# A change to a kernel

A Trainium2 kernel in Tile for eight cores. Each change is traced through the code before it is run; then its result is given, and at the end why.

## The inputs

From the reference program:

~~~python
kernel_name = 'mk_sandwich_d1_jaxref_r4_3895c6'
_drawn_inputs = setup_float32
def setup_float32(seed: int=0):
    np.random.seed(seed)
    _w = jnp.asarray
    def _L0_attn_setup():
        import jax, jax.numpy as jnp
        import numpy as np
        import math
        B, S, D = (4, 512, 256)
        H = 16
        HD = D // H
        DL = 64
        LAMBDA_DECAY = 0.01
        key = jax.random.key(0)
        ks = jax.random.split(key, 8)
        sc = lambda fan_in: 1.0 / math.sqrt(fan_in)
        return {'x': jax.random.normal(ks[0], (B, S, D), dtype=jnp.float32), 'W_q': jax.random.normal(ks[1], (D, D), dtype=jnp.float32) * sc(D), 'W_k': jax.random.normal(ks[2], (D, D), dtype=jnp.float32) * sc(D), 'W_v': jax.random.normal(ks[3], (D, D), dtype=jnp.float32) * sc(D), 'W_o': jax.random.normal(ks[4], (D, D), dtype=jnp.float32) * sc(D), 'W_down_kv': jax.random.normal(ks[5], (D, DL), dtype=jnp.float32) * sc(D), 'W_up_k': jax.random.normal(ks[6], (DL, D), dtype=jnp.float32) * sc(DL), 'W_up_v': jax.random.normal(ks[7], (DL, D), dtype=jnp.float32) * sc(DL)}
    _L0_attn_in = _L0_attn_setup()
    def _L0_ffn_setup():
        import jax, jax.numpy as jnp
        import numpy as np
        HIDDEN = 256
        N_ROUTED = 16
        N_SHARED = 2
        TOP_K = 2
        MID_R = HIDDEN // 4
        MID_S = HIDDEN // 2
        key = jax.random.key(0)
        ks = jax.random.split(key, 8)
        s = 0.02
        return {'x': jax.random.normal(ks[0], (2, 256, HIDDEN), dtype=jnp.float32), 'router_w': jax.random.normal(ks[1], (HIDDEN, N_ROUTED), dtype=jnp.float32) * s, 'wg_r': jax.random.normal(ks[2], (N_ROUTED, HIDDEN, MID_R), dtype=jnp.float32) * s, 'wu_r': jax.random.normal(ks[3], (N_ROUTED, HIDDEN, MID_R), dtype=jnp.float32) * s, 'wd_r': jax.random.normal(ks[4], (N_ROUTED, MID_R, HIDDEN), dtype=jnp.float32) * s, 'wg_s': jax.random.normal(ks[5], (N_SHARED, HIDDEN, MID_S), dtype=jnp.float32) * s, 'wu_s': jax.random.normal(ks[6], (N_SHARED, HIDDEN, MID_S), dtype=jnp.float32) * s, 'wd_s': jax.random.normal(ks[7], (N_SHARED, MID_S, HIDDEN), dtype=jnp.float32) * s}
    _L0_ffn_in = _L0_ffn_setup()
    _d = {'L0_attn_x': _L0_attn_in['x'], 'L0_attn_W_q': _L0_attn_in['W_q'], 'L0_attn_W_k': _L0_attn_in['W_k'], 'L0_attn_W_v': _L0_attn_in['W_v'], 'L0_attn_W_o': _L0_attn_in['W_o'], 'L0_attn_W_down_kv': _L0_attn_in['W_down_kv'], 'L0_attn_W_up_k': _L0_attn_in['W_up_k'], 'L0_attn_W_up_v': _L0_attn_in['W_up_v'], 'L0_ffn_router_w': _L0_ffn_in['router_w'], 'L0_ffn_wg_r': _L0_ffn_in['wg_r'], 'L0_ffn_wu_r': _L0_ffn_in['wu_r'], 'L0_ffn_wd_r': _L0_ffn_in['wd_r'], 'L0_ffn_wg_s': _L0_ffn_in['wg_s'], 'L0_ffn_wu_s': _L0_ffn_in['wu_s'], 'L0_ffn_wd_s': _L0_ffn_in['wd_s']}
    _x0 = _d['L0_attn_x']
    _d['L0_attn_x'] = jax.random.normal(jax.random.fold_in(jax.random.key(0), 1), (2, 2048, 256), dtype=_x0.dtype)
    del _x0
    return _d
def setup_float32(seed=0):
    import zlib
    import numpy as np
    out = dict(_drawn_inputs(seed))
    spreads = {}
    factors = {}
    for name, (base, spread) in spreads.items():
        noise = np.random.default_rng([zlib.crc32(name.encode()), seed]).standard_normal(out[name].shape)
        drawn = base * np.exp(spread * noise) if base else spread * noise
        out[name] = jnp.asarray(drawn.astype(out[name].dtype))
    for name, factor in factors.items():
        out[name] = (out[name] * factor).astype(out[name].dtype)
    return out
def setup_inputs():
    return {k: jnp.asarray(v).astype(jnp.bfloat16) for k, v in setup_float32(0).items()}
~~~

## The kernel

This version passes the check below. Lines that stand in the diff are not repeated here, as marked.

~~~python
# ... lines 1 to 4 stand in the diff
F32 = mybir.dt.float32
BF = mybir.dt.bfloat16
U32 = mybir.dt.uint32
ALU = mybir.AluOpType
ACTF = mybir.ActivationFunctionType
# ... lines 10 to 16 stand in the diff
    t = np.zeros((4, 128, 12), np.float32)
    dead = (0.0, -200.0)
    for c in range(4):
        for p in range(128):
            before = p % 32 < 16
            lq = math.log(1.0 / 16.0)
            pairs = [
                (-LAM, lq) if before else (LAM, -LAM * 511 + lq),
                (LAM, 0.0) if before else dead,
                dead if before else (-LAM, LAM * 511),
            ]
            for r in (1, 2, 3):
                if c + r < 4:
                    pairs.append(dead if before else (-LAM, -LAM * (512 * r - 511)))
                else:
                    pairs.append((LAM, -LAM * 512 * (4 - r)) if before else dead)
            t[c, p] = np.array(pairs, np.float32).ravel()
# ... lines 34 to 46 stand in the diff
    for m in range(8):
# ... lines 48 to 59 stand in the diff
        xs = [W([128, 4, 256], BF, f"x{r}") for r in range(4)]
        pid = nc.sync.partition_id()
        def load_x(r):
            nc.sync.dma_start(
                out=xs[r][:],
                in_=x[0, bass.ds(((pid + r) % 4) * 512, 512), :].rearrange("(a p) d -> p a d", p=128),
            )
        wk = W([128, 2, 256], BF, "wk")
        wv = W([128, 2, 256], BF, "wv")
        wq = W([128, 2, 256], BF, "wq")
        wd = W([128, 2, 64], BF, "wd")
# ... lines 71 to 102 stand in the diff
                    out=dst[:, k, 0:1024].rearrange("p (e m) -> p e m", m=64),
                    in_=ins[r_][:, k * 128 : (k + 1) * 128, :].rearrange("e p m -> p e m"),
                )
                nc.sync.dma_start(
# ... lines 107 to 152 stand in the diff
            return ap.rearrange("p (h d) -> p h d", d=16).unsqueeze(2).to_broadcast([p, n, 2, 16])
        def stats(blocks, n, name):
            st = sb.tile([128, n, 6], F32, name=name + "st", tag=f"st{n}")
            mv = sb.tile([128, n, 2], F32, name=name + "mv", tag=f"mv{n}", bufs=4)
            for i in range(n):
                nc.vector.bn_stats(st[:, i, :], blocks[i])
                nc.vector.bn_aggr(mv[:, i, :], st[:, i, :])
            ve = sb.tile([128, n], F32, name=name + "ve", tag=f"ve{n}")
            nc.vector.tensor_scalar(ve[:], mv[:, :, 1], EPS, None, op0=ALU.add)
            rs = sb.tile([128, n], F32, name=name + "rs", tag=f"rs{n}", bufs=4)
# ... lines 163 to 191 stand in the diff
                )
            if r == 0:
                nc.vector.tensor_tensor(kp[:, g, :], p, fac[1][:], op=ALU.mult)
                nc.vector.tensor_tensor(km[:, g, :], p, fac[2][:], op=ALU.mult)
# ... lines 196 to 209 stand in the diff
                        p[:, (a % 2) * 256 : (a % 2) * 256 + 256],
                        lhsT=xnT[r][:, k, a * 128 : (a + 1) * 128],
                        rhs=wcv[:, k, :],
                        start=k == 0,
                        stop=k == 1,
                    )
            nc.vector.tensor_copy(
# ... lines 217 to 400 stand in the diff
                            stop=k == 1,
                        )
                th = sb.tile([128, 512], F32, name="th", tag="th")
# ... lines 404 to 508 stand in the diff
~~~

## The check

Each version is built for the chip and then run in the instruction-level simulator with its race detector on. The run must end, and the outputs must be finite and agree with the reference within bounds. A version can fail by a data race, a semaphore race, a deadlock, NaN or inf, wrong values, a read of memory that it has not written, or a refusal by the build. The simulator fills memory that was never written with NaN and refuses most reads of bytes that still belong to an earlier tile. Tile gives a tile its slot at its first write; tiles of one tag take their slots in the order in which the code first writes them, while other ready work may be reordered; a deadlock over slots is found when the kernel is built.

## Change 1, to the kernel above

~~~diff
--- before.py
+++ after.py
@@ -1,4 +1,6 @@
 import math
+from contextlib import ExitStack
+import ml_dtypes
 import numpy as np
 import concourse.bass as bass
 from concourse import mybir
@@ -10,7 +12,6 @@
 AX = mybir.AxisListType
 LAM = 0.01
 EPS = 1e-5
-PIECES = [(0, 384), (384, 128)]
 def input_shard_spec():
     return {"L0_attn_x": ("core_a", None, None)}
 def _tables():
@@ -34,13 +35,12 @@
     return t
 def kernel(tc, ins, outs):
     nc = tc.nc
-    np_bf = mybir.dt.np(BF) if hasattr(mybir.dt, "np") else None
-    import ml_dtypes
     np_bf = ml_dtypes.bfloat16
     x = ins["L0_attn_x"]
     out = outs[0]
     tab_d = nc.inline_tensor(_tables(), name="facs")
     ident_d = nc.inline_tensor(np.eye(128).astype(np_bf), name="ident_bf")
+    identf_d = nc.inline_tensor(np.eye(128).astype(np.float32), name="ident_f32")
     jj, ii = np.meshgrid(np.arange(128), np.arange(128), indexing="ij")
     dm_d = nc.inline_tensor(np.exp(-2 * LAM * np.maximum(jj - ii, 0)).astype(np.float32), name="dmat")
     sel = np.zeros((16, 8, 128), np.float32)
@@ -48,12 +48,10 @@
         sel[2 * m, m, :64] = 1
         sel[2 * m + 1, m, 64:] = 1
     sel_d = nc.inline_tensor(sel.reshape(16, 1024).astype(np_bf), name="selmat")
-    from contextlib import ExitStack
     with ExitStack() as es:
         wp = es.enter_context(tc.sbuf_pool(name="wp", bufs=1))
         sb = es.enter_context(tc.sbuf_pool(name="sb", bufs=2))
         pp = es.enter_context(tc.sbuf_pool(name="pp", bufs=6))
-        ps = es.enter_context(tc.psum_pool(name="ps", bufs=2))
         pm = es.enter_context(tc.psum_pool(name="pm", bufs=1))
         def W(shape, dt, name):
             return wp.tile(shape, dt, name=name)
@@ -71,32 +69,33 @@
         wuk = W([64, 256], BF, "wuk")
         wuv = W([64, 256], BF, "wuv")
         ident = W([128, 128], BF, "ident")
+        identf = W([128, 128], F32, "identf")
         tab = W([128, 12], F32, "tab")
-        dm = W([128, 128], F32, "dm")
+        dm = W([128, 1, 128], F32, "dm")
         load_x(0)
-        nc.scalar.dma_start(out=ident[:], in_=ident_d[:, :])
         nc.scalar.dma_start(out=wk[:], in_=ins["L0_attn_W_k"][:, :].rearrange("(k p) d -> p k d", p=128))
         nc.scalar.dma_start(out=wv[:], in_=ins["L0_attn_W_v"][:, :].rearrange("(k p) d -> p k d", p=128))
+        nc.gpsimd.dma_start(out=ident[:], in_=ident_d[:, :])
         nc.scalar.dma_start(out=wd[:], in_=ins["L0_attn_W_down_kv"][:, :].rearrange("(k p) d -> p k d", p=128))
         nc.sync.dma_start(
             out=tab[:], in_=tab_d[bass.ds(pid % 4, 1), :, :].rearrange("a p f -> p (a f)")
         )
+        nc.scalar.dma_start(out=wq[:], in_=ins["L0_attn_W_q"][:, :].rearrange("(k p) d -> p k d", p=128))
         nc.sync.dma_start(out=wuk[:], in_=ins["L0_attn_W_up_k"][:, :])
-        nc.sync.dma_start(out=wq[:], in_=ins["L0_attn_W_q"][:, :].rearrange("(k p) d -> p k d", p=128))
         nc.sync.dma_start(out=wuv[:], in_=ins["L0_attn_W_up_v"][:, :])
         load_x(1)
+        nc.sync.dma_start(out=dm[:, 0, :], in_=dm_d[:, :])
         load_x(2)
         load_x(3)
-        nc.sync.dma_start(out=dm[:], in_=dm_d[:, :])
-        wo = W([128, 4, 256], BF, "wo")
-        nc.gpsimd.memset(wo[:], 0.0)
-        wo_src = ins["L0_attn_W_o"][:, :].rearrange("(g h d) n -> h d g n", g=4, h=4)
-        for h in range(4):
-            nc.gpsimd.dma_start(out=wo[32 * h : 32 * h + 16, :, :], in_=wo_src[h])
+        wo = W([128, 2, 256], BF, "wo")
         rw = W([128, 2, 16], BF, "rw")
-        nc.sync.dma_start(out=rw[:], in_=ins["L0_ffn_router_w"][:, :].rearrange("(k p) e -> p k e", p=128))
         wg = W([128, 2, 1280], BF, "wg")
         wu = W([128, 2, 1280], BF, "wu")
+        wdn = W([128, 10, 256], BF, "wdn")
+        selt = W([16, 1024], BF, "selt")
+        nc.sync.dma_start(out=identf[:], in_=identf_d[:, :])
+        nc.sync.dma_start(out=wo[:], in_=ins["L0_attn_W_o"][:, :].rearrange("(k p) n -> p k n", p=128))
+        nc.sync.dma_start(out=rw[:], in_=ins["L0_ffn_router_w"][:, :].rearrange("(k p) e -> p k e", p=128))
         for dst, r_, s_ in ((wg, "L0_ffn_wg_r", "L0_ffn_wg_s"), (wu, "L0_ffn_wu_r", "L0_ffn_wu_s")):
             for k in range(2):
                 nc.sync.dma_start(
@@ -107,46 +106,33 @@
                     out=dst[:, k, 1024:1280].rearrange("p (e m) -> p e m", m=128),
                     in_=ins[s_][:, k * 128 : (k + 1) * 128, :].rearrange("e p m -> p e m"),
                 )
-        wdn = W([128, 10, 256], BF, "wdn")
         nc.sync.dma_start(
             out=wdn[:, 0:8, :],
             in_=ins["L0_ffn_wd_r"][:, :, :].rearrange("e m d -> (e m) d").rearrange("(t p) d -> p t d", p=128),
         )
         nc.sync.dma_start(out=wdn[:, 8:10, :], in_=ins["L0_ffn_wd_s"][:, :, :].rearrange("n p d -> p n d"))
-        selt = W([16, 1024], BF, "selt")
         nc.sync.dma_start(out=selt[:], in_=sel_d[:, :])
+        mhalf = W([128, 4], F32, "mhalf")
+        nc.vector.memset(mhalf[:], -0.5)
         io512 = W([128, 512], F32, "io512")
         nc.gpsimd.iota(io512[:], pattern=[[1, 512]], base=0, channel_multiplier=0, allow_small_or_imprecise_dtypes=True)
-        io16 = W([128, 16], F32, "io16")
-        nc.gpsimd.iota(io16[:], pattern=[[1, 16]], base=0, channel_multiplier=0, allow_small_or_imprecise_dtypes=True)
-        mhalf = W([128, 4], F32, "mhalf")
-        nc.gpsimd.memset(mhalf[:], -0.5)
+        io16 = io512[:, 0:16]
         fac = [W([128, 512], F32, f"fac{i}") for i in range(6)]
         def make_fac(i):
             nc.scalar.activation(
                 fac[i][:], io512[:], ACTF.Exp, bias=tab[:, 2 * i + 1 : 2 * i + 2], scale=tab[:, 2 * i : 2 * i + 1]
             )
         vs = W([128, 16, 16, 32], BF, "vs")
-        nc.gpsimd.memset(vs[:, 0:4, :, 16:32], 1.0)
-        nc.gpsimd.memset(vs[:, 4:16, :, 16:32], 1.0)
         qs = W([128, 4, 512], BF, "qs")
         kp = W([128, 4, 512], BF, "kp")
         km = W([128, 4, 512], BF, "km")
         ko = W([128, 4, 3, 512], BF, "ko")
-        class Banks:
-            def __init__(self, big):
-                self.big, self.t, self.i = big, None, 3
-            def get(self, dt=F32):
-                n = 512 if dt == F32 else 1024
-                if not self.big:
-                    return pm.tile([128, n], dt, name="m", tag="m")[:]
-                if dt != F32:
-                    return ps.tile([128, 3 * n], dt, name="sbf", tag="s")[:, 0:n]
-                if self.i == 3:
-                    self.t, self.i = ps.tile([128, 3, 512], F32, name="s", tag="s"), 0
-                self.i += 1
-                return self.t[:, self.i - 1, :]
-        misc, big = Banks(False), Banks(True)
+        def misc(dt=F32):
+            return pm.tile([128, 512 if dt == F32 else 1024], dt, name="m", tag="m")[:]
+        def banks(pool):
+            def get(dt=F32):
+                return pool.tile([128, 512 if dt == F32 else 1024], dt, name="w", tag="w")[:]
+            return get
         def dup(ap):
             p = ap.shape[0]
             n = ap.shape[1] // 16
@@ -163,29 +149,31 @@
             nc.gpsimd.tensor_tensor(rs[:], ve[:], mhalf[:, 0:n], op=ALU.pow)
             return mv, rs
         xnT = [None] * 4
-        def prep_x(r, bk, act):
+        def prep_x(r, bk, first):
             mv, rs = stats([xs[r][:, a, :] for a in range(4)], 4, "x")
             xn = sb.tile([128, 4, 256], BF, name="xn", tag="xn")
             for a in range(4):
-                nc.vector.tensor_scalar(
+                eng = nc.vector if first and a % 2 == 0 else nc.gpsimd
+                eng.tensor_scalar(
                     xn[:, a, :], xs[r][:, a, :], mv[:, a, 0:1], rs[:, a : a + 1], op0=ALU.subtract, op1=ALU.mult
                 )
             t = W([128, 2, 512], BF, f"xnT{r}")
-            p = bk.get(BF)
+            p = bk(BF)
             for k in range(2):
                 for a in range(4):
                     nc.tensor.transpose(
                         p[:, k * 512 + a * 128 : k * 512 + (a + 1) * 128], xn[:, a, k * 128 : (k + 1) * 128], ident[:]
                     )
-            if act:
-                nc.scalar.copy(t[:].rearrange("p k n -> p (k n)"), p)
-            else:
-                nc.vector.tensor_copy(t[:].rearrange("p k n -> p (k n)"), p)
+                if first and k == 0:
+                    nc.scalar.copy(t[:, k, :], p[:, k * 512 : (k + 1) * 512])
+                else:
+                    nc.vector.tensor_copy(t[:, k, :], p[:, k * 512 : (k + 1) * 512])
             xnT[r] = t
         wck = W([128, 2, 512], BF, "wck")
         wcv = W([128, 2, 256], BF, "wcv")
+        wqd = W([128, 2, 512], BF, "wqd")
         def prep_k(r, g, bk):
-            p = bk.get()
+            p = bk()
             for k in range(2):
                 nc.tensor.matmul(
                     p, lhsT=wck[:, k, g * 128 : (g + 1) * 128], rhs=xnT[r][:, k, :], start=k == 0, stop=k == 1
@@ -196,14 +184,14 @@
             else:
                 nc.vector.tensor_tensor(ko[:, g, r - 1, :], p, fac[2 + r][:], op=ALU.mult)
         def prep_q(g, bk):
-            p = bk.get()
+            p = bk()
             for k in range(2):
                 nc.tensor.matmul(
                     p, lhsT=wqd[:, k, g * 128 : (g + 1) * 128], rhs=xnT[0][:, k, :], start=k == 0, stop=k == 1
                 )
             nc.vector.tensor_tensor(qs[:, g, :], p, fac[0][:], op=ALU.mult)
         def prep_v(r, a2, bk):
-            p = bk.get()
+            p = bk()
             for a in (2 * a2, 2 * a2 + 1):
                 for k in range(2):
                     nc.tensor.matmul(
@@ -217,184 +205,170 @@
                 vs[:, 4 * r + 2 * a2 : 4 * r + 2 * a2 + 2, :, 0:16],
                 p.rearrange("p (a h d) -> p a h d", a=2, d=16),
             )
-        def prep_w():
+        def prep_w(bk):
             wkvT = W([128, 2, 256], BF, "wkvT")
-            p = misc.get()
+            p = bk()
             for dt_ in range(2):
                 for k in range(2):
                     o = p[:, dt_ * 256 + k * 128 : dt_ * 256 + (k + 1) * 128]
                     nc.tensor.matmul(o, lhsT=wk[:, k, dt_ * 128 : (dt_ + 1) * 128], rhs=ident[:], start=True, stop=False)
                     nc.tensor.matmul(o, lhsT=wv[:, k, dt_ * 128 : (dt_ + 1) * 128], rhs=ident[:], start=False, stop=True)
-            nc.vector.tensor_copy(wkvT[:].rearrange("p a b -> p (a b)"), p)
+            nc.scalar.copy(wkvT[:].rearrange("p a b -> p (a b)"), p)
             wcT = W([64, 256], BF, "wcT")
-            p = misc.get()
+            p = bk()
             for dt_ in range(2):
                 nc.tensor.matmul(p[0:64, 0:256], lhsT=wd[:, dt_, :], rhs=wkvT[:, dt_, :], start=dt_ == 0, stop=dt_ == 1)
-            nc.vector.tensor_copy(wcT[:], p[0:64, 0:256])
-            for k in range(2):
-                p = big.get()
+            nc.scalar.copy(wcT[:], p[0:64, 0:256])
+            for k in range(2):
+                p = bk()
                 nc.tensor.matmul(p, lhsT=wcT[:, k * 128 : (k + 1) * 128], rhs=dup(wuk[:]), start=True, stop=True)
                 nc.scalar.copy(wck[:, k, :], p)
-            p = big.get()
+            p = bk()
             for k in range(2):
                 nc.tensor.matmul(
                     p[:, k * 256 : (k + 1) * 256], lhsT=wcT[:, k * 128 : (k + 1) * 128], rhs=wuv[:], start=True, stop=True
                 )
-            nc.vector.tensor_copy(wcv[:].rearrange("p k n -> p (k n)"), p)
-        un = W([128, 4, 512], BF, "un")
-        shuf = [16] * 16 + [16] * 16
-        def attention(q0, n):
-            kpb = 512 // n if 512 % n == 0 else 1
-            seq = [(g, kb0, h) for g in range(4) for kb0 in range(0, 16, kpb) for h in range(4)]
-            tiles = [seq[i : i + 3] for i in range(0, len(seq), 3)]
-            accs = {}
-            def qk(t):
-                s = ps.tile([128, 3, 512], F32, name="s", tag="s")
-                pt = pp.tile([128, 3, 512], BF, name="p", tag="p")
-                for i, (g, kb0, h) in enumerate(t):
+            nc.scalar.copy(wcv[:].rearrange("p k n -> p (k n)"), p)
+        order = []
+        for a in range(4):
+            if a < 3:
+                order += [(a, g, r, h) for r in range(4) for g in range(4) for h in range(4)]
+            else:
+                order += [(a, g, r, h) for g in range(4) for r in range(4) for h in range(4)]
+        tiles = [order[i : i + 3] for i in range(0, len(order), 3)]
+        accs = {}
+        def qk(ps, t):
+            s = ps.tile([128, 3, 512], F32, name="s", tag="s")
+            pt = pp.tile([128, 3, 512], BF, name="p", tag="p")
+            for kk in range(4):
+                for i, (a, g, r, h) in enumerate(t):
                     rows = slice(32 * h, 32 * h + 32)
-                    for kk in range(kpb):
-                        kb, c0 = kb0 + kk, kk * n
-                        if kb >= 4:
-                            nc.tensor.matmul(
-                                s[:, i, c0 : c0 + n],
-                                lhsT=ko[rows, g, kb // 4 - 1, (kb % 4) * 128 : (kb % 4 + 1) * 128],
-                                rhs=qs[rows, g, q0 : q0 + n],
-                                start=True,
-                                stop=True,
-                            )
-                        else:
-                            lo = min(max(kb * 128 - q0, 0), n)
-                            for src, a, b in ((km, 0, lo), (kp, lo, n)):
-                                if a < b:
-                                    nc.tensor.matmul(
-                                        s[:, i, c0 + a : c0 + b],
-                                        lhsT=src[rows, g, kb * 128 : (kb + 1) * 128],
-                                        rhs=qs[rows, g, q0 + a : q0 + b],
-                                        start=True,
-                                        stop=True,
-                                    )
-                            if lo < n and kb * 128 >= q0:
-                                nc.vector.tensor_tensor(
-                                    s[:, i, c0 + lo : c0 + lo + 128], s[:, i, c0 + lo : c0 + lo + 128], dm[:], op=ALU.mult
-                                )
-                w = kpb * n
-                nc.scalar.activation(pt[:, 0 : len(t), 0:w], s[:, 0 : len(t), 0:w], ACTF.Exp)
-                return pt
-            def pv(t, pt):
-                for i, (g, kb0, h) in enumerate(t):
-                    if (kb0, h) == (0, 0):
-                        accs[g] = pm.tile([128, 512], F32, name="acc", tag="acc")
-                    for kk in range(kpb):
-                        kb = kb0 + kk
-                        nc.tensor.matmul(
-                            accs[g][32 * h : 32 * h + 32, 0:n],
-                            lhsT=vs[:, kb, 4 * g + h, :],
-                            rhs=pt[:, i, kk * n : kk * n + n],
-                            start=kb == 0,
-                            stop=kb == 15,
-                            skip_group_check=True,
-                        )
-                    if kb0 + kpb == 16 and h == 3:
-                        a = accs[g]
-                        rc = sb.tile([128, 512], F32, name="rc", tag="rc")
-                        nc.vector.stream_shuffle(rc[:, 0:n], a[:, 0:n], shuf)
-                        rr = sb.tile([128, 512], F32, name="rr", tag="rr")
-                        nc.vector.reciprocal(rr[:, 0:n], rc[:, 0:n])
-                        nc.vector.tensor_tensor(un[:, g, q0 : q0 + n], a[:, 0:n], rr[:, 0:n], op=ALU.mult)
-            pend = []
-            for t in tiles:
-                pend.append((t, qk(t)))
-                if len(pend) > 2:
-                    pv(*pend.pop(0))
-                yield
-            while pend:
-                pv(*pend.pop(0))
-            yield
-        def post(q0, n, bk, pi):
-            nb = n // 128
-            b0 = q0 // 128
-            x1 = W([128, nb, 256], F32, f"x1_{pi}")
-            x2T = W([128, 2, n], BF, f"x2T_{pi}")
-            for b in range(nb):
-                y = bk.get()[:, 0:256]
-                for g in range(4):
+                    cols = slice(kk * 128, kk * 128 + 128)
+                    if r == 0:
+                        kt = (kp if kk <= a else km)[rows, g, cols]
+                    else:
+                        kt = ko[rows, g, r - 1, cols]
                     nc.tensor.matmul(
-                        y, lhsT=un[:, g, q0 + b * 128 : q0 + (b + 1) * 128], rhs=wo[:, g, :], start=g == 0, stop=g == 3
+                        s[:, i, cols], lhsT=kt, rhs=qs[rows, g, a * 128 : (a + 1) * 128], start=True, stop=True
                     )
-                ysb = sb.tile([128, 256], F32, name="ysb", tag="ysb")
-                nc.vector.tensor_copy(ysb[:], y)
-                mv, rs = stats([ysb[:]], 1, "y")
-                t0 = sb.tile([128, 256], F32, name="t0", tag="t0")
-                nc.vector.tensor_scalar(t0[:], ysb[:], mv[:, 0, 0:1], rs[:, 0:1], op0=ALU.subtract, op1=ALU.mult)
-                nc.vector.tensor_tensor(x1[:, b, :], t0[:], xs[0][:, b0 + b, :], op=ALU.add)
-                mv2, rs2 = stats([x1[:, b, :]], 1, "z")
-                x2 = sb.tile([128, 256], BF, name="x2", tag="x2")
-                nc.vector.tensor_scalar(x2[:], x1[:, b, :], mv2[:, 0, 0:1], rs2[:, 0:1], op0=ALU.subtract, op1=ALU.mult)
-                p = bk.get(BF)
-                for k in range(2):
-                    nc.tensor.transpose(p[:, k * 128 : (k + 1) * 128], x2[:, k * 128 : (k + 1) * 128], ident[:])
-                nc.vector.tensor_copy(
-                    x2T[:, :, b * 128 : (b + 1) * 128], p[:, 0:256].rearrange("p (k n) -> p k n", k=2)
-                )
-                yield
-            lp = bk.get()
-            for b in range(nb):
-                for k in range(2):
+            own = [i for i, (a, g, r, h) in enumerate(t) if r == 0]
+            while own:
+                n = sum(1 for i in own if t[i][0] == t[own[0]][0])
+                a, i = t[own[0]][0], own[0]
+                v = s[:, i : i + n, a * 128 : (a + 1) * 128]
+                nc.vector.tensor_tensor(v, v, dm[:].to_broadcast([128, n, 128]), op=ALU.mult)
+                own = own[n:]
+            nc.scalar.activation(pt[:, 0 : len(t), :], s[:, 0 : len(t), :], ACTF.Exp)
+            return pt
+        def pv(t, pt):
+            done = []
+            for i, (a, g, r, h) in enumerate(t):
+                if a not in accs:
+                    accs[a] = pm.tile([128, 512], F32, name="acc", tag="acc")
+                for kk in range(4):
                     nc.tensor.matmul(
-                        lp[:, b * 16 : (b + 1) * 16],
-                        lhsT=x2T[:, k, b * 128 : (b + 1) * 128],
-                        rhs=rw[:, k, :],
-                        start=k == 0,
-                        stop=k == 1,
+                        accs[a][32 * h : 32 * h + 32, g * 128 : (g + 1) * 128],
+                        lhsT=vs[:, 4 * r + kk, 4 * g + h, :],
+                        rhs=pt[:, i, kk * 128 : (kk + 1) * 128],
+                        start=(g, r, kk) == (0, 0, 0),
+                        stop=(r, kk) == (3, 3),
+                        skip_group_check=True,
                     )
-            lg = W([128, nb, 16], F32, f"lg_{pi}")
-            nc.vector.tensor_copy(lg[:].rearrange("p b e -> p (b e)"), lp[:, 0 : nb * 16])
-            mx = W([128, nb], F32, f"mx_{pi}")
-            nc.vector.reduce_max(mx[:], lg[:], axis=AX.X)
-            e = W([128, nb, 16], F32, f"e_{pi}")
-            nc.vector.tensor_tensor(e[:], lg[:], mx[:].unsqueeze(2).to_broadcast([128, nb, 16]), op=ALU.subtract)
+                if (r, h) == (3, 3):
+                    if a == 3:
+                        done.append((a, [g]))
+                    elif g == 3:
+                        done.append((a, [0, 1, 2, 3]))
+            return done
+        osb = {}
+        def norm(a, gs, bk):
+            if a not in osb:
+                osb[a] = W([128, 256], BF, f"o_{a}")
+            g0, n = gs[0], len(gs)
+            u = sb.tile([128, 512], F32, name="u", tag="u")
+            nc.vector.tensor_copy(u[:, 0 : n * 128], accs[a][:, g0 * 128 : (g0 + n) * 128])
+            p = bk()
+            for i in range(n):
+                nc.tensor.transpose(p[:, i * 128 : (i + 1) * 128], u[:, i * 128 : (i + 1) * 128], identf[:])
+            v = p[:, 0 : n * 128].rearrange("p (h d) -> p h d", d=32)
+            rc = sb.tile([128, 16], F32, name="rc", tag="rc")
+            nc.vector.reciprocal(rc[:, 0 : 4 * n], v[:, :, 16])
+            nc.vector.tensor_tensor(
+                osb[a][:, g0 * 64 : (g0 + n) * 64].rearrange("p (h d) -> p h d", d=16),
+                v[:, :, 0:16],
+                rc[:, 0 : 4 * n].unsqueeze(2).to_broadcast([128, 4 * n, 16]),
+                op=ALU.mult,
+            )
+        def post(a, bk, tail):
+            def T(shape, dt, name):
+                return W(shape, dt, f"{name}_{a}")
+            p = bk(BF)
+            for k in range(2):
+                nc.tensor.transpose(p[:, k * 128 : (k + 1) * 128], osb[a][:, k * 128 : (k + 1) * 128], ident[:])
+            oT = sb.tile([128, 2, 128], BF, name="oT", tag="oT")
+            nc.vector.tensor_copy(oT[:].rearrange("p k n -> p (k n)"), p[:, 0:256])
+            yield
+            y = bk()[:, 0:256]
+            for k in range(2):
+                nc.tensor.matmul(y, lhsT=oT[:, k, :], rhs=wo[:, k, :], start=k == 0, stop=k == 1)
+            mv, rs = stats([y], 1, "y")
+            t0 = sb.tile([128, 256], F32, name="t0", tag="t0")
+            nc.vector.tensor_scalar(t0[:], y, mv[:, 0, 0:1], rs[:, 0:1], op0=ALU.subtract, op1=ALU.mult)
+            add = nc.vector if tail else nc.gpsimd
+            x1 = T([128, 256], F32, "x1")
+            add.tensor_tensor(x1[:], t0[:], xs[0][:, a, :], op=ALU.add)
+            yield
+            mv, rs = stats([x1[:]], 1, "z")
+            x2 = sb.tile([128, 256], BF, name="x2", tag="x2")
+            nc.vector.tensor_scalar(x2[:], x1[:], mv[:, 0, 0:1], rs[:, 0:1], op0=ALU.subtract, op1=ALU.mult)
+            p = bk(BF)
+            for k in range(2):
+                nc.tensor.transpose(p[:, k * 128 : (k + 1) * 128], x2[:, k * 128 : (k + 1) * 128], ident[:])
+            x2T = T([128, 2, 128], BF, "x2T")
+            nc.vector.tensor_copy(x2T[:].rearrange("p k n -> p (k n)"), p[:, 0:256])
+            yield
+            lp = bk()[:, 0:16]
+            for k in range(2):
+                nc.tensor.matmul(lp, lhsT=x2T[:, k, :], rhs=rw[:, k, :], start=k == 0, stop=k == 1)
+            mx = T([128, 1], F32, "mx")
+            nc.vector.reduce_max(mx[:], lp, axis=AX.X)
+            e = T([128, 16], F32, "e")
+            nc.vector.tensor_scalar(e[:], lp, mx[:, 0:1], None, op0=ALU.subtract)
             nc.scalar.activation(e[:], e[:], ACTF.Exp)
-            sm = W([128, nb], F32, f"sm_{pi}")
+            top = T([128, 8], F32, "top")
+            idx = T([128, 8], U32, "idx")
+            nc.vector.max_with_indices(top[:], idx[:], e[:])
+            idf = T([128, 2], F32, "idf")
+            nc.vector.tensor_copy(idf[:], idx[:, 0:2])
+            sm = T([128, 1], F32, "sm")
             nc.vector.reduce_sum(sm[:], e[:], axis=AX.X)
-            top = W([128, nb, 8], F32, f"top_{pi}")
-            idx = W([128, nb, 8], U32, f"idx_{pi}")
-            for b in range(nb):
-                nc.vector.max_with_indices(top[:, b, :], idx[:, b, :], e[:, b, :])
-            idf = W([128, nb, 2], F32, f"idf_{pi}")
-            nc.vector.tensor_copy(idf[:], idx[:, :, 0:2])
-            den = W([128, nb], F32, f"den_{pi}")
-            nc.vector.reduce_sum(den[:], top[:, :, 0:2], axis=AX.X)
+            den = T([128, 1], F32, "den")
+            nc.vector.reduce_sum(den[:], top[:, 0:2], axis=AX.X)
             nc.vector.scalar_tensor_tensor(den[:], sm[:], 1e-9, den[:], op0=ALU.mult, op1=ALU.add)
-            nc.vector.tensor_scalar(den[:], den[:], 2.0, None, op0=ALU.mult)
             nc.vector.reciprocal(den[:], den[:])
-            wt = W([128, nb, 2], F32, f"wt_{pi}")
-            nc.vector.tensor_tensor(wt[:], top[:, :, 0:2], den[:].unsqueeze(2).to_broadcast([128, nb, 2]), op=ALU.mult)
-            cb = W([128, nb, 2, 16], BF, f"cb_{pi}")
-            comb = W([128, nb, 16], BF, f"comb_{pi}")
-            for b in range(nb):
-                for j in range(2):
-                    nc.vector.tensor_scalar(
-                        cb[:, b, j, :], io16[:], idf[:, b, j : j + 1], wt[:, b, j : j + 1], op0=ALU.is_equal, op1=ALU.mult
-                    )
-            nc.vector.tensor_tensor(comb[:], cb[:, :, 0, :], cb[:, :, 1, :], op=ALU.add)
-            combT = W([16, n], BF, f"combT_{pi}")
-            p = bk.get(BF)
-            for b in range(nb):
-                nc.tensor.transpose(p[0:16, b * 128 : (b + 1) * 128], comb[:, b, :], ident[:])
-            nc.vector.tensor_copy(combT[:], p[0:16, 0:n])
-            yield
-            mpb = 512 // n if 512 % n == 0 else 1
-            hT = W([128, 10, n], BF, f"hT_{pi}")
-            m = 0
-            while m < 10:
-                cnt = min(mpb, (8 if m < 8 else 10) - m)
-                w = cnt * n
-                gp = bk.get()
+            wt = T([128, 2], F32, "wt")
+            nc.vector.tensor_scalar(wt[:], top[:, 0:2], den[:, 0:1], 0.5, op0=ALU.mult, op1=ALU.mult)
+            cb = T([128, 2, 16], BF, "cb")
+            for j in range(2):
+                nc.vector.tensor_scalar(
+                    cb[:, j, :], io16, idf[:, j : j + 1], wt[:, j : j + 1], op0=ALU.is_equal, op1=ALU.mult
+                )
+            comb = T([128, 16], BF, "comb")
+            nc.vector.tensor_tensor(comb[:], cb[:, 0, :], cb[:, 1, :], op=ALU.add)
+            yield
+            p = bk(BF)
+            nc.tensor.transpose(p[0:16, 0:128], comb[:], ident[:])
+            combT = T([16, 128], BF, "combT")
+            nc.vector.tensor_copy(combT[:], p[0:16, 0:128])
+            yield
+            hT = T([128, 10, 128], BF, "hT")
+            for m, cnt in ((8, 2), (0, 4), (4, 4)):
+                w = cnt * 128
+                gp = bk()
                 for i in range(cnt):
                     for k in range(2):
                         nc.tensor.matmul(
-                            gp[:, i * n : (i + 1) * n],
+                            gp[:, i * 128 : (i + 1) * 128],
                             lhsT=wg[:, k, (m + i) * 128 : (m + i + 1) * 128],
                             rhs=x2T[:, k, :],
                             start=k == 0,
@@ -404,105 +378,106 @@
                 nc.scalar.activation(th[:, 0:w], gp[:, 0:w], ACTF.Tanh, scale=0.5)
                 t1 = sb.tile([128, 512], BF, name="t1", tag="t1")
                 nc.vector.scalar_tensor_tensor(t1[:, 0:w], th[:, 0:w], 1.0, gp[:, 0:w], op0=ALU.add, op1=ALU.mult)
-                if m < 8:
-                    cp = bk.get()
-                    for i in range(cnt):
-                        nc.tensor.matmul(
-                            cp[:, i * n : (i + 1) * n],
-                            lhsT=selt[:, (m + i) * 128 : (m + i + 1) * 128],
-                            rhs=combT[:, :],
-                            start=True,
-                            stop=True,
-                        )
-                    t2 = sb.tile([128, 512], BF, name="t2", tag="t2")
-                    nc.vector.tensor_tensor(t2[:, 0:w], t1[:, 0:w], cp[:, 0:w], op=ALU.mult)
-                    sc = 1.0
-                else:
-                    t2, sc = t1, 0.5
-                up = bk.get()
+                yield
+                up = bk()
                 for i in range(cnt):
                     for k in range(2):
                         nc.tensor.matmul(
-                            up[:, i * n : (i + 1) * n],
+                            up[:, i * 128 : (i + 1) * 128],
                             lhsT=wu[:, k, (m + i) * 128 : (m + i + 1) * 128],
                             rhs=x2T[:, k, :],
                             start=k == 0,
                             stop=k == 1,
                         )
-                nc.vector.scalar_tensor_tensor(
-                    hT[:, m : m + cnt, :].rearrange("p a n -> p (a n)"),
-                    t2[:, 0:w],
-                    sc,
-                    up[:, 0:w],
-                    op0=ALU.mult,
-                    op1=ALU.mult,
-                )
-                m += cnt
+                hv = hT[:, m : m + cnt, :].rearrange("p a n -> p (a n)")
+                if m == 8:
+                    nc.vector.scalar_tensor_tensor(hv, t1[:, 0:w], 0.5, up[:, 0:w], op0=ALU.mult, op1=ALU.mult)
+                    yield
+                    continue
+                t2 = sb.tile([128, 512], BF, name="t2", tag="t2")
+                nc.vector.tensor_tensor(t2[:, 0:w], t1[:, 0:w], up[:, 0:w], op=ALU.mult)
                 yield
-            fin = W([128, nb, 256], BF, f"fin_{pi}")
-            for b in range(nb):
-                y = bk.get()[:, 0:256]
-                for m in range(10):
+                cp = bk()
+                for i in range(cnt):
                     nc.tensor.matmul(
-                        y, lhsT=hT[:, m, b * 128 : (b + 1) * 128], rhs=wdn[:, m, :], start=m == 0, stop=m == 9
+                        cp[:, i * 128 : (i + 1) * 128],
+                        lhsT=selt[:, (m + i) * 128 : (m + i + 1) * 128],
+                        rhs=combT[:, :],
+                        start=True,
+                        stop=True,
                     )
-                ysb = sb.tile([128, 256], F32, name="ysb", tag="ysb")
-                nc.vector.tensor_copy(ysb[:], y)
-                mv, rs = stats([ysb[:]], 1, "y")
-                t0 = sb.tile([128, 256], F32, name="t0", tag="t0")
-                nc.vector.tensor_scalar(t0[:], ysb[:], mv[:, 0, 0:1], rs[:, 0:1], op0=ALU.subtract, op1=ALU.mult)
-                nc.vector.tensor_tensor(fin[:, b, :], t0[:], x1[:, b, :], op=ALU.add)
+                nc.vector.tensor_tensor(hv, t2[:, 0:w], cp[:, 0:w], op=ALU.mult)
                 yield
-            every = W([128, 8, nb * 256], BF, f"every_{pi}")
+            y = bk()[:, 0:256]
+            for j, m in enumerate((8, 9, 0, 1, 2, 3, 4, 5, 6, 7)):
+                nc.tensor.matmul(y, lhsT=hT[:, m, :], rhs=wdn[:, m, :], start=j == 0, stop=j == 9)
+            mv, rs = stats([y], 1, "y")
+            t0 = sb.tile([128, 256], F32, name="t0", tag="t0")
+            nc.vector.tensor_scalar(t0[:], y, mv[:, 0, 0:1], rs[:, 0:1], op0=ALU.subtract, op1=ALU.mult)
+            fin = T([128, 256], BF, "fin")
+            add.tensor_tensor(fin[:], t0[:], x1[:], op=ALU.add)
+            every = T([128, 8, 256], BF, "every")
             with tc.collective(replica_groups=[list(range(8))], shared_outs=[every[:]], sems=1) as cc:
                 (recv,) = cc.sems
-                cc.remote_dma_broadcast_einops(
-                    every[:], fin[:].rearrange("p b d -> p (b d)"), remote_sem=recv, repeat="R p f -> S p R f"
-                )
+                cc.remote_dma_broadcast_einops(every[:], fin[:], remote_sem=recv, repeat="R p f -> S p R f")
                 cc.wait_inc(recv, 16, acquire=[every[:]])
             o = out[:, :, :].rearrange("z s d -> (z s) d").rearrange("(r a p) d -> p r a d", r=8, p=128)
-            for b in range(nb):
-                nc.sync.dma_start(out=o[:, :, b0 + b, :], in_=every[:, :, b * 256 : (b + 1) * 256])
-            yield
-        wqd = W([128, 2, 512], BF, "wqd")
-        nc.scalar.copy(
-            wqd[:].rearrange("p k n -> p (k n)").rearrange("p (h t d) -> p h t d", t=2, d=16),
-            dup(wq[:].rearrange("p k n -> p (k n)")),
-        )
-        for i in range(6):
-            make_fac(i)
-        prep_w()
-        prep_x(0, big, True)
-        prep_q(0, big)
-        prep_k(0, 0, big)
-        prep_v(0, 0, big)
-        prep_v(0, 1, big)
+            nc.sync.dma_start(out=o[:, :, a, :], in_=every[:])
+            yield
         bg = []
+        with tc.psum_pool(name="pw", bufs=6) as pw:
+            bk = banks(pw)
+            prep_w(bk)
+            nc.scalar.copy(
+                wqd[:].rearrange("p k n -> p (k n)").rearrange("p (h t d) -> p h t d", t=2, d=16),
+                dup(wq[:].rearrange("p k n -> p (k n)")),
+            )
+            make_fac(0)
+            make_fac(1)
+            prep_x(0, bk, True)
+            prep_q(0, bk)
+            prep_k(0, 0, bk)
+            make_fac(2)
+            prep_q(1, bk)
+            prep_k(0, 1, bk)
+            nc.gpsimd.memset(vs[:, 0:4, :, 16:32], 1.0)
+            prep_v(0, 0, bk)
+            prep_v(0, 1, bk)
+            for i in (3, 4, 5):
+                make_fac(i)
+        nc.gpsimd.memset(vs[:, 4:16, :, 16:32], 1.0)
+        bg += [(0, lambda: prep_q(2, misc)), (0, lambda: prep_k(0, 2, misc))]
+        bg += [(1, lambda: prep_x(1, misc, False)), (1, lambda: prep_q(3, misc)), (1, lambda: prep_k(0, 3, misc))]
         for r in (1, 2, 3):
-            at = (1, 4, 9)[r - 1]
-            bg.append((at, lambda r=r: prep_x(r, misc, False)))
+            at = 5 * r - 2
+            if r > 1:
+                bg.append((at - 1, lambda r=r: prep_x(r, misc, False)))
             bg.append((at, lambda r=r: prep_k(r, 0, misc)))
             bg.append((at, lambda r=r: prep_v(r, 0, misc)))
             bg.append((at, lambda r=r: prep_v(r, 1, misc)))
-        for g in (1, 2, 3):
-            at = 21 * g - 9
-            bg.append((at, lambda g=g: prep_q(g, misc)))
-            for r in range(4):
-                bg.append((at + 2 * r, lambda g=g, r=r: prep_k(r, g, misc)))
-        t = 0
-        prev = None
-        for pi, (q0, n) in enumerate(PIECES):
-            last = pi == len(PIECES) - 1
-            t_p = 0
-            for _ in attention(q0, n):
-                while bg and bg[0][0] <= t:
+            for g in (1, 2, 3):
+                bg.append((at + g, lambda r=r, g=g: prep_k(r, g, misc)))
+        gens = []
+        with tc.psum_pool(name="ps", bufs=2, reuse_waits="tile") as ps:
+            pend = []
+            def drain():
+                for a, gs in pv(*pend.pop(0)):
+                    norm(a, gs, misc)
+                    if a < 3:
+                        gens.append(post(a, misc, False))
+            for ti, t in enumerate(tiles):
+                while bg and bg[0][0] <= ti:
                     bg.pop(0)[1]()
-                t += 1
-                t_p += 1
-                if prev is not None:
-                    next(prev, None)
-            while prev is not None and next(prev, 1) is None:
+                pend.append((t, qk(ps, t)))
+                if len(pend) > 2:
+                    drain()
+                if gens and next(gens[0], 1) == 1:
+                    gens.pop(0)
+            while pend:
+                drain()
+        for gen in gens:
+            for _ in gen:
                 pass
-            prev = post(q0, n, big if last else misc, pi)
-        for _ in prev:
-            pass
+        with tc.psum_pool(name="pt", bufs=6, reuse_waits="tile") as ptail:
+            for _ in post(3, banks(ptail), True):
+                pass
~~~

### Trace

1. Hunks in order.
- Imports move to the top. `PIECES` goes.
- `identf_d` is added, an fp32 identity. Pool `ps` is no longer opened at the start.
- Loads are reordered, `dm` becomes [128,1,128], `wo` becomes [128,2,256], and `identf` is new.
- `mhalf` moves to VectorE, `io16` becomes a slice of `io512`, and the `vs` memsets move later. `Banks` becomes `misc` (tag m) and `banks(pool)` (tag w).
- `prep_x` splits its work over VectorE and GpSimd. `prep_w` takes `bk`, and its copies go to ScalarE.
- `qk`/`pv` walk (a, g, r, h) with one `acc` bank per query block. `norm` transposes in fp32. `post` handles one block of 128 rows.
- The driver reorders the `make_fac` calls and opens pools `pw`, `ps` and `pt` in turn.

2. PSUM space. `pm` has tags m and acc with one buffer each, 2 banks. `pw` has 6 × 1 bank, `ps` has 2 × 3 banks, and `pt` has 6 × 1. At most one of these three is open beside `pm`, so the total is 8 banks of 8. It fits exactly.

3. Loads. `wo` takes W_o rows as `"(k p) n"`, row 128k+p. `norm` writes `osb[a]` columns g0*64 + head*16 + d, which is head 4g+h in natural order, and `oT` transposes 128-column pieces. The row orders agree. `dm[:, 0, :]` is written by a DMA before `qk` reads `dm`. `identf` is loaded before `norm`.

4. `prep_x`: does GpSimd touch PSUM? Its operands are `xn`, `xs`, `mv` and `rs`, all in SBUF. The PSUM copies are on ScalarE and VectorE. In `post`, `add` on GpSimd reads `t0`, `xs` and `x1`, also SBUF. The Trainium skill (PSUM page) forbids only PSUM operands there, so this closes.

5. `qk`, order by hand. Tile 0 is (0,0,0,h=0,1,2) and writes banks 0, 1 and 2 of `s`. For every kk, item i stays in bank i with row tile h of that item. Could two row tiles write one bank? No, since a bank has one item. For a=0: kk=0 uses `kp`, kk=1..3 use `km`. For a=3: all four use `kp`. That equals the old split at `kb*128 - q0`. The `own` list for tile 21 (items 63, 64, 65) is [1,2], n=2, a=1, contiguous. Tile 85 has the one item 255, and `len(t)` limits the Exp.

6. `pv` flags. For a=0 the first matmul in quadrant h is (g,r,kk)=(0,0,0) with start. It clears that bank × quadrant. g=1..3 at r=0, kk=0 then find clear bits and overwrite, on disjoint columns, and later ones accumulate. This is the idiom the Trainium skill allows on its PSUM page: the first flag only on the first matmul in the bank × quadrant. For a=3, g is outermost and only g=0 starts; g=1..3 write disjoint columns, so finished columns survive.

7. Slot of `acc`. Tile 21 holds item 63 (a=0, last) and items 64, 65 (a=1). `pv` writes `accs[1]` in code before `norm(0)` copies `accs[0]`, with one slot. Is that a cycle? The copy into `u` needs only the finished matmuls of a=0 and a slot of `u`. Neither waits for `accs[1]`, and ready VectorE work may be scheduled ahead of the blocked matmul. No cycle is visible.

8. `norm`. The transpose puts queries on partitions and 32h+d along columns. `v[:, :, 16]` is the ones-column sum, since `vs[..., 16:32]` is 1.0. The `tensor_tensor` has one PSUM input, `v`, and one SBUF input, `rc`.

9. `bg` timing. The list is ordered 0,0,1,1,1,3,3,3,4,5,6,7,8,8,8,9,10,11,12,13,... Group g=2 of r=0 is first read by tile 2 (item 8) and is made at 0. g=3 is read by tile 4 and made at 1. `ko` for r=1, g=0 is read by tile 5 (item 16) and made at 3. r=2, g=0 is read by tile 10 and made at 8. r=3, g=0 is read by tile 16 and made at 13; r=3, g=3 is read by tile 20 and made at 16. All come before their reads.

10. `post` chunks. Each `misc()` tile is filled and consumed before the next `yield`, for example `gp` before the `up` chunk, so interleaved work does not hold tag m twice. The weight `0.5 * top * den` equals the old doubled denominator.

11. Factor tables: who writes each `fac[i]` before its first read? The only writer is `make_fac(i)`. The before version ran `for i in range(6): make_fac(i)` ahead of all prep. The new order is `make_fac(0)`, `make_fac(1)`, `prep_x(0, bk, True)`, `prep_q(0, bk)`, `prep_k(0, 0, bk)`, `make_fac(2)`. `prep_q` reads `fac[0]`, already written.

12. `prep_k(0, 0, bk)` has r == 0 and runs `nc.vector.tensor_tensor(kp[:, g, :], p, fac[1][:], op=ALU.mult)`, fine, then `nc.vector.tensor_tensor(km[:, g, :], p, fac[2][:], op=ALU.mult)`. Could `fac[2]` have been written under another name? `fac = [W([128, 512], F32, f"fac{i}") ...]` gives each its own tile in the one-buffer pool, and no memset covers it. At that call nothing has written `fac2`.

13. Could the scheduler move `make_fac(2)` ahead of this read? Dependencies follow the traced order: the read comes first, so the later activation is a write after a read and must stay behind it. The read has no producer to wait for. It would take 512 columns of never-written SBUF, and the tile does not even have a slot by then. `prep_k(0, 1, bk)` comes after `make_fac(2)` and is sound. Only g=0 of `km` is hit, on every core and every schedule. It feeds the blocks kk > a of g=0.

14. Weighing. The `acc` slot crossing in step 7 is only a possible concern and appears to close. The read of `fac[2]` is certain and comes early, before any attention tile. Any NaN in the output would come after this read. The forecast is a failure as a read of unwritten memory.

Verdict before the run: it reads memory that it has not written, or goes out of bounds (chance of passing: 4 in 100).

### Result

The version read memory that it had not written, or went out of bounds.

~~~text
concourse.bass_interp.WorkerFailure: Worker process crashed during simulation: 1 (exit code 1), 2 (exit code 1), 3 (exit code 1), 4 (exit code 1), 5 (exit code 1), 6 (exit code 1), 7 (exit code 1), 8 (exit code 1)
Worker 1 raised RuntimeError: Attempt to read data for sbuf tensor fac2_161 (id: 30) accessed memory that's uninitialized
(The other workers' errors are in this exception's `raised`, and on stderr.)
~~~

## Trying a fix

Steps 12 and 13 found this fault: the message's `fac2_161` is `fac[2]`, read by `prep_k(0, 0, bk)` for `km` before `make_fac(2)` writes it. The repair must place that writer before the first reader; swapping the two calls keeps the new schedule.

~~~diff
--- before.py
+++ after.py
@@ -437,6 +437,6 @@
             prep_x(0, bk, True)
             prep_q(0, bk)
+            make_fac(2)
             prep_k(0, 0, bk)
-            make_fac(2)
             prep_q(1, bk)
             prep_k(0, 1, bk)
~~~

The `km` product now depends on the activation that writes `fac[2]`. The tables 3 to 5 are still made before any `ko` product, so no sibling slip remains. No tile is added and PSUM stays at 2 + 6 banks. The remaining risk is a fault that the early stop hid, chiefly the nested accumulation groups; they appear sound by recount. Chance of passing: 86 in 100.

The patched version passed the check.

The run confirms that `fac[2]` is now written before its first reader and that the `acc` slot crossing does not stop the build; the patched version was not run on a chip. The swap cures the fault. It gives up only the placing of `prep_k(0, 0, bk)` ahead of the third table, and the rest of the change stays. Directly after `make_fac(1)` would also have served.

## Why change 1 failed

Tile orders accesses as the code traces them, so a read that is traced before the tile's only writer has no producer to wait for. The rule comes from Tile's dependency tracking. Before the change, `for i in range(6): make_fac(i)` ran ahead of every `prep_k` call and protected the `km` line. A chip would be harmed too (not run): the g = 0 slice of `km` would be scaled by whatever bytes lay in SBUF.

The trace in hindsight. Steps 11 to 13 decided it, and they hold.

Step 5's `own` list for tile 21 is right: items 63, 64 and 65 are (0,3,3,3), (1,0,0,0) and (1,0,0,1), so the indices are [1,2] and n=2. For tile 0 the same code gives `own` = [0,1,2].

Step 7 names rightly what the copy into `u` waits for, but left its conclusion open ("No cycle is visible"). The patched version keeps the same one-slot `acc` crossing, and its pass settles that doubt for the build.

To carry over. When a change splits an up-front loop of table builds into single calls placed among their users, list every table that each user reads, including the second multiply inside a helper such as `prep_k`, and check that each build is traced before the first such call.
